# A change to a kernel

A Trainium2 kernel in raw Bass for eight cores. Each change is traced through the code before it is run; then its result is given, and at the end why.

## The inputs

From the reference program:

~~~python
kernel_name = 'mk_sandwich_d1_jaxref_2048_8c7254'
def setup_inputs(seed: int = 0):
    np.random.seed(seed)
    _w = jnp.asarray
    def _L0_attn_setup():
        import jax, jax.numpy as jnp
        import numpy as np
        HIDDEN = 2048
        HEADS = 16
        HEAD_DIM = HIDDEN // HEADS
        NEG = -10000000000.0
        key = jax.random.key(seed)
        k1, k2, k3 = jax.random.split(key, 3)
        x = jax.random.normal(k1, (2, 2048, HIDDEN), dtype=jnp.float32)
        w_qkv = jax.random.normal(k2, (HIDDEN, 3 * HIDDEN), dtype=jnp.float32) / np.sqrt(HIDDEN)
        w_out = jax.random.normal(k3, (HIDDEN, HIDDEN), dtype=jnp.float32) / np.sqrt(HIDDEN)
        return {'x': x, 'w_qkv': w_qkv, 'w_out': w_out}
    _L0_attn_in = _L0_attn_setup()
    def _L0_ffn_setup():
        import jax, jax.numpy as jnp
        import numpy as np
        NUM_EXPERTS = 8
        RANK = 16
        TOP_K = 2
        SCALING = 32.0 / RANK
        IN_F = 2048
        OUT_F = 2048
        key = jax.random.key(seed)
        k1, k2, k3, k4, k5 = jax.random.split(key, 5)
        B, T = (4, 2048)
        x = jax.random.normal(k1, (B, T, IN_F), dtype=jnp.float32)
        bound_w = 1.0 / np.sqrt(IN_F)
        weight = jax.random.uniform(k2, (OUT_F, IN_F), jnp.float32, -bound_w, bound_w)
        lora_A = jax.random.uniform(k3, (NUM_EXPERTS, RANK, IN_F), jnp.float32, -bound_w, bound_w)
        lora_B = 0.02 * jax.random.normal(k4, (NUM_EXPERTS, OUT_F, RANK), dtype=jnp.float32)
        router_w = jax.random.uniform(k5, (NUM_EXPERTS, IN_F), jnp.float32, -bound_w, bound_w)
        return {'x': x, 'weight': weight, 'lora_A': lora_A, 'lora_B': lora_B, 'router_w': router_w}
    _L0_ffn_in = _L0_ffn_setup()
    _d = {
        "L0_attn_x": _L0_attn_in["x"],
        "L0_attn_w_qkv": _L0_attn_in["w_qkv"],
        "L0_attn_w_out": _L0_attn_in["w_out"],
        "L0_ffn_weight": _L0_ffn_in["weight"],
        "L0_ffn_lora_A": _L0_ffn_in["lora_A"],
        "L0_ffn_lora_B": _L0_ffn_in["lora_B"],
        "L0_ffn_router_w": _L0_ffn_in["router_w"],
    }
    _x0 = _d["L0_attn_x"]
    _d["L0_attn_x"] = jax.random.normal(jax.random.fold_in(jax.random.key(seed), 1), (8, 2048, 2048), dtype=_x0.dtype)
    del _x0
    return _d
~~~

## The kernel

This version passes the check below. Parts that the changes do not touch are left out, as marked.

~~~python
import numpy as np
import ml_dtypes
import concourse.bass as bass
import concourse.mybir as mybir
from concourse.bass_utils import run_bass_kernel_spmd
from contextlib import ExitStack
F32 = mybir.dt.float32
BF16 = mybir.dt.bfloat16
AF = mybir.ActivationFunctionType
ALU = mybir.AluOpType
AX = mybir.AxisListType
S = 2048
D = 2048
H = 16
DH = 128
NT = 16
NCH = 16
EXP_BIAS = -20.0
EPS = 1e-5
QSCALE = float(1.0 / np.sqrt(128.0))
UNITS = []
for _b in range(4):
# ... lines 23 to 27 left out
NU = len(UNITS)
AT = {u: i for i, u in enumerate(UNITS)}
# ... lines 30 to 32 left out
RING = 20
def unit_of_tile(x):
    i = 0
    while SC0[i + 1] <= x:
        i += 1
    return i
def score_bank(x):
    return (4, 5)[x % 2] if x >= SC0[NU - 1] else (4, 5, 2)[x % 3]
def score_bank_before(x):
    for y in range(x - 1, max(x - 6, -1), -1):
        if score_bank(y) == score_bank(x):
            return y + 1
    return 0
def av_bank(a):
    return 6 if a >= 4 * (NU - 1) - 1 or a % 2 == 0 else 3
STEPS_UNIT = 12
STEPS_LAST = 12
LN_STEPS = {4: (0, 0), 6: (0, 1), 8: (1, 0), 10: (1, 1)}
def steps(i):
    return STEPS_LAST if i == NU else STEPS_UNIT
def scores_at(i, k):
    if i < 1:
        return []
    n = SC0[i] - SC0[i - 1]
    return [j for j in range(n) if j * 10 // n == k]
def av_at(i, k):
    out = []
    if i >= 2 and k == 0:
        out.append((i - 2, 3))
    if 1 <= i and 9 <= k <= 11:
        out.append((i - 1, k - 9))
    return out
PE_TILES = 8
VW = 144
def build_program():
    nc = bass.Bass("TRN2", target_bir_lowering=False,
                   dynamic_dma_scratch_size=16384)
    x_in = nc.dram_tensor("x", [S, D], F32, kind="ExternalInput").ap()
    wqkv = nc.dram_tensor("wqkv", [H, D, 384], F32, kind="ExternalInput").ap()
    w_out = nc.dram_tensor("w_out", [D, D], F32, kind="ExternalInput").ap()
    weightT = nc.dram_tensor("weightT", [D, D], F32, kind="ExternalInput").ap()
    ra_in = nc.dram_tensor("ra", [D, 136], F32, kind="ExternalInput").ap()
    bflat_in = nc.dram_tensor("bflat", [128, D], F32, kind="ExternalInput").ap()
    out = nc.dram_tensor("out", [S, D], F32, kind="ExternalOutput").ap()
# ... lines 77 to 84 left out
    with ExitStack() as st:
        en = st.enter_context
        def sem(name):
            return nc.alloc_semaphore(name)
        R1 = en(nc.sbuf_tensor("R1", [128, 32768], BF16))
        R2 = en(nc.sbuf_tensor("R2", [128, 32768], BF16))
        R3 = en(nc.sbuf_tensor("R3", [128, 38912], BF16))
        cbuf = en(nc.sbuf_tensor("cbuf", [128, 544], mybir.dt.uint8))
        sst = en(nc.sbuf_tensor("sst", [128, 8 * 32], F32))
        srcp = en(nc.sbuf_tensor("srcp", [128, 4], F32))
        PS = en(nc.psum_tensor("PS", [128, 4096], F32))
# ... lines 96 to 98 left out
        EBIAS = scon[:, 0:1]
        EPSC = scon[:, 1:2]
        wbf = R3[:, 0:12288]
# ... lines 102 to 104 left out
        Vaug = R3[:, 18432:23040]
        expT = R3[:, 23040:33280]
        att = R3[:, 33280:34304]
        xln = R3[:, 34304:38400]
        wT = R3[:, 6144:38912]
        xr = [R3[:, 2048 * s:2048 * s + 2048].bitcast(F32) for s in range(3)]
        xstage = [R2[:, 16384 + 4096 * s:16384 + 4096 * s + 4096].bitcast(F32)
                  for s in range(4)]
# ... lines 113 to 121 left out
        snm = small[:, 32:34]
        x2s = R1[:, 16384:20480].bitcast(F32)
        ost = [R1[:, 20480:24576].bitcast(F32), R1[:, 24576:28672].bitcast(F32)]
        def bank(n, w=512):
            return PS[:, 512 * n:512 * n + w]
        def tbank(n):
            return PS[:, 512 * n:512 * n + 512].bitcast(BF16)
        def xt_bank(g):
            return 7 - g if g < 8 else 7
        def slot(x):
            return expT[:, 512 * (x % RING):512 * (x % RING) + 512]
        ld_const = sem("ld_const")
        ld_x = [sem("ld_x%d" % s) for s in range(4)]
        ld_w = [sem("ld_w0"), sem("ld_w1")]
        ld_wo = [sem("ld_wo%d" % q) for q in range(4)]
        ld_xr = [sem("ld_xr%d" % s) for s in range(3)]
        ld_wt = sem("ld_wt")
        ld_ra = sem("ld_ra")
        ld_b = sem("ld_b")
        st_out = [sem("st_out0"), sem("st_out1")]
        x_stats = sem("x_stats")
        x_aggr = sem("x_aggr")
        x_log = sem("x_log")
        x_rstd = sem("x_rstd")
        xn_done = sem("xn_done")
        xt_done = sem("xt_done")
        xt_copied = sem("xt_copied")
        xd_moved = [sem("xd_moved0"), sem("xd_moved1")]
        ones_set = sem("ones_set")
# ... lines 151 to 161 left out
        wo_dead = sem("wo_dead")
# ... lines 163 to 168 left out
        x2_done = sem("x2_done")
# ... lines 170 to 186 left out
        f_shift = sem("f_shift")
        rs_done = sem("rs_done")
        o_done = sem("o_done")
        last_sum = sem("last_sum")
        last_dve = sem("last_dve")
        last_act = sem("last_act")
        last_pool = sem("last_pool")
        def bn(s, f):
            return sst[:, 32 * s + 6 * f:32 * s + 6 * f + 6]
        def bns(s):
            return sst[:, 32 * s:32 * s + 24]
        def mv(s):
            return sst[:, 32 * s + 24:32 * s + 26]
        def mean(s):
            return sst[:, 32 * s + 24:32 * s + 25]
        def var(s):
            return sst[:, 32 * s + 25:32 * s + 26]
        def lnv(s):
            return sst[:, 32 * s + 26:32 * s + 27]
        def rstd(s):
            return sst[:, 32 * s + 27:32 * s + 28]
        def shift(s):
            return sst[:, 32 * s + 28:32 * s + 29]
        def pair(q):
            return (2, 4, 6)[q % 3]
        def moved(n):
            return 16 * (n // 2 + 1)
        def sp_program(e):
            def load_x(t):
                if t >= 4:
                    e.wait_ge(xn_done, t - 3)
                e.dma_start(out=xstage[t % 4],
                            in_=x_in[128 * t:128 * t + 128, :]
                            ).then_inc(ld_x[t % 4], 16)
            def turn_tokens(t):
                b, o = t // 4, 128 * (t % 4)
                e.wait_ge(xn_done, t + 1)
                e.dma_start(
                    out=R1[:, 8192 * b:8192 * b + 8192]
                    .rearrange("p (c f) -> p c f", f=512)[:, :, o:o + 128],
                    in_=xln[:, 2048 * (t % 2):2048 * (t % 2) + 2048],
                    transpose=True).then_inc(xd_moved[t % 2], 16)
            def turn_v(i):
                h, b = UNITS[i]
                e.wait_ge(qkv_copied, 3 * i + 3)
                if i == 0:
                    e.wait_ge(ones_set, 1)
                if h >= 2:
                    e.wait_ge(av_done, 4 * (AT[(h - 2, 3)] + 1))
                v = 16 * VW * (h % 2) + VW * 4 * b
                e.dma_start(
                    out=Vaug[:, v:v + 4 * VW]
                    .rearrange("p (k f) -> p k f", f=VW)[:, :, 0:128],
                    in_=VTs[:, 512 * (i % 2):512 * (i % 2) + 512],
                    transpose=True).then_inc(v_moved[i % 2], 16)
            def turn_att(i):
                h, b = UNITS[i]
                e.wait_ge(att_done, 4 * i + 4)
                if b >= 2:
                    e.wait_ge(xn_done, NT)
                e.dma_start(
                    out=R2[:].rearrange("p (t f) -> p t f", f=2048)
                    [:, 4 * b:4 * b + 4, 128 * h:128 * h + 128],
                    in_=att[:, 512 * (i % 2):512 * (i % 2) + 512],
                    transpose=True).then_inc(at_moved[i % 2], 16)
            def load_xr(q):
                if q >= 3:
                    e.wait_ge(x2_done, q - 2)
                e.dma_start(out=xr[q % 3],
                            in_=x_in[128 * (q // 2):128 * (q // 2) + 128,
                                     1024 * (q % 2):1024 * (q % 2) + 1024]
                            ).then_inc(ld_xr[q % 3], 16)
            def turn_x2(t):
                e.wait_ge(x2n_done, t + 1)
                if t < 2:
                    e.wait_ge(wo_dead, t + 1)
                else:
                    e.wait_ge(ff_done, 4 * (t - 2) + 4)
                e.dma_start(
                    out=x2T[t % 2].rearrange("p (c f) -> p c f", f=128),
                    in_=xln2[t % 2], transpose=True).then_inc(x2_moved[t % 2], 16)
            def store(t):
                e.wait_ge(o_done, 2 * t + 2)
                e.dma_start(out=out[128 * t:128 * t + 128, :], in_=ost[t % 2]
                            ).then_inc(st_out[t % 2], 16)
            e.dma_start(out=cbuf[:], in_=consts_t.ap()).then_inc(ld_const, 16)
            for t in range(9):
                load_x(t)
            for i in range(NU + 1):
                if i >= 1:
                    turn_v(i - 1)
                if i == NU:
                    e.wait_ge(qkv_done, 3 * (AT[(14, 3)] + 1))
                    for q in range(3):
                        load_xr(q)
                if i >= 2:
                    turn_att(i - 2)
                for t in (5 + 2 * i, 6 + 2 * i):
                    if t + 4 < NT:
                        load_x(t + 4)
                    if PE_TILES <= t < NT:
                        turn_tokens(t)
            turn_att(NU - 1)
            for q in range(3, 2 * NT):
                load_xr(q)
            turn_x2(0)
            turn_x2(1)
            for t in range(1, NT):
                if t + 1 < NT:
                    turn_x2(t + 1)
                store(t - 1)
            for f in (0, 2, 1, 3):
                if f < 2:
                    e.wait_ge(last_dve, f + 1)
                else:
                    e.wait_ge(last_pool, f - 1)
                e.dma_start(out=out[128 * (NT - 1):128 * NT, 512 * f:512 * f + 512],
                            in_=ost[1][:, 512 * f:512 * f + 512]
                            ).then_inc(st_out[1], 16)
            e.wait_ge(st_out[0], 16 * 8)
            e.wait_ge(st_out[1], 16 * 11)
        def pool_program(e):
            for h in range(H):
                p = h % 2
                if h >= 2:
                    e.wait_ge(qkv_done, 3 * (AT[(h - 2, 3)] + 1))
                e.dma_start(
                    out=wbf[:, 6144 * p:6144 * p + 6144]
                    .rearrange("p (x f) -> p x f", f=384),
                    in_=wqkv[h].rearrange("(x p) f -> p x f", p=128)
                ).then_inc(ld_w[p], 16)
            for q in range(4):
                e.wait_ge(qkv_done, 3 * (AT[(15, q)] + 1))
                for f in range(4):
                    e.dma_start(
                        out=R1[:, 8192 * q:8192 * q + 8192]
                        .rearrange("p (x f) -> p x f", f=2048)
                        [:, :, 512 * f:512 * f + 512],
                        in_=w_out[512 * q:512 * q + 512, 512 * f:512 * f + 512]
                        .rearrange("(x p) f -> p x f", p=128)
                    ).then_inc(ld_wo[q], 16)
            for hh in range(2):
                if hh == 0:
                    e.wait_ge(av_done, 4 * NU)
                else:
                    e.wait_ge(at_moved[0], moved(NU - 2))
                    e.wait_ge(at_moved[1], moved(NU - 1))
                for f in range(4):
                    e.dma_start(
                        out=wT[:, 16384 * hh:16384 * hh + 16384]
                        .rearrange("p (x f) -> p x f", f=2048)
                        [:, :, 512 * f:512 * f + 512],
                        in_=weightT[1024 * hh:1024 * hh + 1024,
                                    512 * f:512 * f + 512]
                        .rearrange("(x p) f -> p x f", p=128)
                    ).then_inc(ld_wt, 16)
            e.wait_ge(wo_dead, 1)
            e.dma_start(out=sra.rearrange("p (x f) -> p x f", f=136),
                        in_=ra_in.rearrange("(x p) f -> p x f", p=128)
                        ).then_inc(ld_ra, 16)
            e.wait_ge(x2_moved[0], moved(0))
            for f in range(4):
                e.dma_start(out=sbf[:, 512 * f:512 * f + 512],
                            in_=bflat_in[:, 512 * f:512 * f + 512]
                            ).then_inc(ld_b, 16)
            t = NT - 1
            e.wait_ge(st_out[t % 2], 16 * (t // 2))
            for f in (2, 3):
                e.wait_ge(last_act, f - 1)
                e.tensor_tensor(ost[t % 2][:, 512 * f:512 * f + 512],
                                x2s[:, 512 * f:512 * f + 512],
                                R2[:, 2048 * t + 512 * f:2048 * t + 512 * f + 512],
                                ALU.add).then_inc(last_pool)
        def pe_program(e):
            def token_transposes(g):
                t, f = g // 2, g % 2
                e.wait_ge(xn_done, t + 1)
                if g >= 8:
                    e.wait_ge(xt_copied, g)
                to = tbank(xt_bank(g))
                for j in range(8):
                    c = 2048 * (t % 2) + 1024 * f + 128 * j
                    ins = e.transpose(to[:, 128 * j:128 * j + 128],
                                      xln[:, c:c + 128], sid)
                ins.then_inc(xt_done)
            def project(i, k):
                h, b = UNITS[i]
                m = k // 4
                g = 3 * i + m
                if k == 0:
                    e.wait_ge(ld_w[h % 2], 16 * (h // 2 + 1))
                    if b < 2:
                        e.wait_ge(xt_copied, 8 * b + 8)
                    else:
                        e.wait_ge(xd_moved[0], moved(4 * b + 2 - PE_TILES))
                        e.wait_ge(xd_moved[1], moved(4 * b + 3 - PE_TILES))
                if k % 4 == 0 and g >= 2:
                    e.wait_ge(qkv_copied, g - 1)
                to = bank(g % 2)
                for c in range(4 * (k % 4), 4 * (k % 4) + 4):
                    w = 6144 * (h % 2) + 384 * c + 128 * m
                    x = 8192 * b + 512 * c
                    ins = e.matmul(to, wbf[:, w:w + 128], R1[:, x:x + 512],
                                   start=(c == 0), stop=(c == 15))
                if k % 4 == 3:
                    ins.then_inc(qkv_done)
            def score(i, j):
                h, b = UNITS[i]
                x = SC0[i] + j
                if j == 0:
                    e.wait_ge(qkv_copied, 3 * i + 2)
                before = score_bank_before(x)
                if before:
                    e.wait_ge(exp_done, before)
                o = 128 * max(j - 4 * b, 0)
                kq = 2048 * (h % 2) + 128 * j
                q = 512 * (i % 2)
                e.matmul(bank(score_bank(x))[:, o:512], Kb[:, kq:kq + 128],
                         Qr[:, q + o:q + 512], start=True, stop=True
                         ).then_inc(sc_done)
            def attend(i, u):
                h, b = UNITS[i]
                a = 4 * i + u
                last = 4 * b + u
                e.wait_ge(v_moved[i % 2], moved(i))
                e.wait_ge(exp_done, SC0[i] + last + 1)
                e.wait_ge(mask_done, a + 1)
                if a >= 4 * (NU - 1) - 1:
                    e.wait_ge(att_done, a)
                elif a >= 2:
                    e.wait_ge(att_done, a - 1)
                to = bank(av_bank(a))
                for j in range(last + 1):
                    v = 16 * VW * (h % 2) + VW * j
                    ins = e.matmul(to[:, 0:129],
                                   slot(SC0[i] + j)[:, 128 * u:128 * u + 128],
                                   Vaug[:, v:v + 129],
                                   start=(j == 0), stop=(j == last))
                ins.then_inc(av_done)
            def heads_turned(b):
                n = AT[(15, b)]
                e.wait_ge(at_moved[n % 2], moved(n))
                e.wait_ge(at_moved[(n - 1) % 2], moved(n - 1))
            def out_project(t, c, f):
                return e.matmul(bank(4 * (t % 2) + f),
                                R2[:, 2048 * t + 128 * c:
                                   2048 * t + 128 * c + 128],
                                R1[:, 2048 * c + 512 * f:
                                   2048 * c + 512 * f + 512],
                                start=(c == 0), stop=(c == 15))
# ... lines 437 to 439 left out
            for i in range(NU + 1):
                for k in range(steps(i)):
# ... lines 442 to 449 left out
                        if k % 4 == 0:
                            e.wait_ge(ld_wo[k // 4], 64)
                        for f in range(4):
                            out_project(0, k, f)
                    for j in scores_at(i, k):
                        score(i - 1, j)
                    if i < 2 and k in LN_STEPS:
                        d, f = LN_STEPS[k]
                        token_transposes(2 * (4 + 2 * i + d) + f)
                    for n, u in av_at(i, k):
                        attend(n, u)
            e.wait_ge(exp_done, SC0[NU])
            for c in range(12):
                out_project(1, c, 0)
            attend(NU - 1, 3)
# ... lines 465 to 478 left out
            for t in range(2, NT):
                e.wait_ge(x2_done, 2 * (t - 2) + 2)
                if t % 4 == 0:
                    heads_turned(t // 4)
# ... lines 483 to 487 left out
                else:
                    for c in range(NCH):
                        for f in range(4):
                            ins = out_project(t, c, f)
                            if c == 15:
                                ins.then_inc(op_done)
                        if c in (4, 8):
                            ins.then_inc(wo_dead)
            def feed(t, f):
                q = 2 * t + f // 2
                if f % 2 == 0:
                    if q >= 3:
                        e.wait_ge(o_done, q - 2)
                    elif q >= 1:
                        e.wait_ge(x2_done, 2 * NT)
                to = bank(pair(q) + f % 2)
                for c in range(NCH):
                    if f == 1 and c == 6 and t >= 1:
                        turn_u(t)
                    e.matmul(to, x2T[t % 2][:, 128 * c:128 * c + 128],
                             wT[:, 2048 * c + 512 * f:2048 * c + 512 * f + 512],
                             start=(c == 0), stop=False)
            def route(t):
                if t == 0:
                    e.wait_ge(ld_ra, 16)
                if t >= 1:
                    e.wait_ge(ut_copied, t)
                for c in range(NCH):
                    ins = e.matmul(bank(1)[:, 0:136],
                                   x2T[t % 2][:, 128 * c:128 * c + 128],
                                   sra[:, 136 * c:136 * c + 136],
                                   start=(c == 0), stop=(c == 15))
                ins.then_inc(aux_done)
            def turn_u(t):
                e.wait_ge(u_done, t + 1)
                e.transpose(tbank(1)[:, 0:128], su, sid).then_inc(ut_done)
            def feed_experts(t, f):
                q = 2 * t + f // 2
                e.matmul(bank(pair(q) + f % 2), sut,
                         sbf[:, 512 * f:512 * f + 512],
                         start=False, stop=True).then_inc(ff_done)
# ... lines 529 to 552 left out
        def dve_program(e):
            def x_statistics(t):
                e.wait_ge(ld_x[t % 4], 16 * (t // 4 + 1))
                for f in range(4):
                    ins = e.bn_stats(bn(t % 2, f),
                                     xstage[t % 4][:, 512 * f:512 * f + 512])
                ins.then_inc(x_stats)
                e.wait_ge(x_stats, t + 1)
                e.bn_aggr(mv(t % 2), bns(t % 2)).then_inc(x_aggr)
            def x_norm(t):
                e.wait_ge(x_aggr, t + 1)
                e.wait_ge(x_rstd, t + 1)
                if t >= 2:
                    if t - 2 < PE_TILES:
                        e.wait_ge(xt_done, 2 * (t - 2) + 2)
                    else:
                        e.wait_ge(xd_moved[t % 2], moved(t - 2 - PE_TILES))
                e.tensor_scalar(xln[:, 2048 * (t % 2):2048 * (t % 2) + 2048],
                                xstage[t % 4], mean(t % 2), rstd(t % 2),
                                ALU.subtract, ALU.mult).then_inc(xn_done)
            def copy_projection(i, m):
                h, b = UNITS[i]
                g = 3 * i + m
                e.wait_ge(qkv_done, g + 1)
                if m == 0:
                    if i >= 2:
                        e.wait_ge(sc_done, SC0[i - 1])
                    e.tensor_scalar(Qr[:, 512 * (i % 2):512 * (i % 2) + 512],
                                    bank(g % 2), QSCALE, None, ALU.mult
                                    ).then_inc(qkv_copied)
                elif m == 1:
                    if h >= 2:
                        e.wait_ge(sc_done, SC0[AT[(h - 2, 3)] + 1])
                    k = 2048 * (h % 2) + 512 * b
                    e.tensor_copy(Kb[:, k:k + 512], bank(g % 2)
                                  ).then_inc(qkv_copied)
                else:
                    if i >= 2:
                        e.wait_ge(v_moved[i % 2], moved(i - 2))
                    e.tensor_copy(VTs[:, 512 * (i % 2):512 * (i % 2) + 512],
                                  bank(g % 2)).then_inc(qkv_copied)
            def mask(i, s):
                _, b = UNITS[i]
                x = SC0[i] + 4 * b + s
                e.wait_ge(exp_done, x + 1)
                d = slot(x)[:, 128 * s:128 * s + 128]
                e.tensor_tensor(d, d, stri, ALU.mult).then_inc(mask_done)
            def norm_att(i, u):
                a = 4 * i + u
                r = a % 4
                e.wait_ge(av_done, a + 1)
                e.reciprocal(srcp[:, r:r + 1], bank(av_bank(a))[:, 128:129]
                             ).then_inc(rcp_done)
                e.wait_ge(rcp_done, a + 1)
                if i >= 2:
                    e.wait_ge(at_moved[i % 2], moved(i - 2))
                d = 512 * (i % 2) + 128 * u
                e.tensor_scalar(att[:, d:d + 128], bank(av_bank(a))[:, 0:128],
                                srcp[:, r:r + 1], None, ALU.mult
                                ).then_inc(att_done)
            for t in range(4):
                x_statistics(t)
                x_norm(t)
            e.memset(Vaug, 1.0).then_inc(ones_set)
            x_statistics(4)
            x_norm(4)
            for i in range(NU + 1):
                for k in range(steps(i)):
                    if i < 6 and k == 0:
                        x_statistics(5 + 2 * i)
                    if i < 6 and k == 2:
                        x_norm(5 + 2 * i)
                    if i < 5 and k == 5:
                        x_statistics(6 + 2 * i)
                    if i < 5 and k == 7:
                        x_norm(6 + 2 * i)
                    if i >= 1 and k >= 1:
                        _, b = UNITS[i - 1]
                        for j in scores_at(i, k - 1):
                            if j >= 4 * b:
                                mask(i - 1, j - 4 * b)
                    if i < NU and k % 4 == 3:
                        copy_projection(i, k // 4)
                    for n, u in av_at(i, k):
                        norm_att(n, u)
            norm_att(NU - 1, 3)
            def o_statistics(t):
                s = 2 + t % 2
                for f in range(4):
                    e.wait_ge(op_done, 4 * t + f + 1)
                    ins = e.bn_stats(bn(s, f), bank(4 * (t % 2) + f))
                ins.then_inc(o_stats)
                e.wait_ge(o_stats, t + 1)
                e.bn_aggr(mv(s), bns(s)).then_inc(o_aggr)
                e.wait_ge(o_aggr, t + 1)
                e.wait_ge(o_rstd, t + 1)
                e.tensor_scalar(shift(s), mean(s), rstd(s), -1.0, ALU.mult,
                                ALU.mult).then_inc(o_shift)
            def o_apply(t):
                s = 2 + t % 2
                for hf in range(2):
                    q = 2 * t + hf
                    e.wait_ge(xs_done, q + 1)
                    e.scalar_tensor_tensor(
                        R2[:, 2048 * t + 1024 * hf:2048 * t + 1024 * hf + 1024],
                        bank(4 * (t % 2) + 2 * hf, 1024), rstd(s), xr[q % 3],
                        ALU.mult, ALU.add).then_inc(x2_done)
            def n_statistics(t):
                s = 4 + t % 2
                e.wait_ge(x2_done, 2 * t + 2)
                for f in range(4):
                    ins = e.bn_stats(bn(s, f), R2[:, 2048 * t + 512 * f:
                                                  2048 * t + 512 * f + 512])
                ins.then_inc(n_stats)
                e.wait_ge(n_stats, t + 1)
                e.bn_aggr(mv(s), bns(s)).then_inc(n_aggr)
            def n_norm(t):
                s = 4 + t % 2
                e.wait_ge(n_aggr, t + 1)
                e.wait_ge(n_rstd, t + 1)
                if t < 2:
                    e.wait_ge(wo_dead, t + 1)
                else:
                    e.wait_ge(x2_moved[t % 2], moved(t - 2))
                e.tensor_scalar(xln2[t % 2], R2[:, 2048 * t:2048 * t + 2048],
                                mean(s), rstd(s), ALU.subtract, ALU.mult
                                ).then_inc(x2n_done)
            for t in range(NT):
                if t == NT - 1:
                    n_norm(0)
                    n_norm(1)
                o_statistics(t)
                o_apply(t)
                if t in (6, 7):
                    n_statistics(t - 6)
            def f_statistics(t, f):
                s = 6 + t % 2
                e.wait_ge(ff_done, 4 * t + f + 1)
                ins = e.bn_stats(bn(s, f), bank(pair(2 * t + f // 2) + f % 2))
                if f == 3:
                    ins.then_inc(f_stats)
                    e.wait_ge(f_stats, t + 1)
                    e.bn_aggr(mv(s), bns(s)).then_inc(f_aggr)
            def f_shifts(t):
                s = 6 + t % 2
                e.wait_ge(f_aggr, t + 1)
                e.wait_ge(f_rstd, t + 1)
                e.tensor_scalar(shift(s), mean(s), rstd(s), -1.0, ALU.mult,
                                ALU.mult).then_inc(f_shift)
            def f_apply(t):
                s = 6 + t % 2
                if t >= 2:
                    e.wait_ge(st_out[t % 2], 16 * (t // 2))
                for hf in range(2):
                    e.wait_ge(rs_done, 2 * t + hf + 1)
                    e.scalar_tensor_tensor(
                        ost[t % 2][:, 1024 * hf:1024 * hf + 1024],
                        bank(pair(2 * t + hf), 1024), rstd(s),
                        x2s[:, 1024 * hf:1024 * hf + 1024],
                        ALU.mult, ALU.add).then_inc(o_done)
            def route(t):
                e.wait_ge(aux_done, t + 1)
                e.max(stop8, bank(1)[:, 0:8]).then_inc(rt_step)
                e.wait_ge(rt_step, 7 * t + 1)
                e.tensor_scalar(snm[:, 0:1], stop8[:, 0:1], -1.0, None,
                                ALU.mult).then_inc(rt_step)
                e.tensor_scalar(ssel, bank(1)[:, 0:8], stop8[:, 1:2], None,
                                ALU.is_ge).then_inc(rt_step)
            def weigh(t):
                e.wait_ge(rt_step, 7 * t + 3)
                e.wait_ge(e8_done, t + 1)
                e.tensor_tensor(sw8, se8, ssel, ALU.mult).then_inc(rt_step)
                e.wait_ge(rt_step, 7 * t + 4)
                e.reduce_sum(snm[:, 1:2], sw8, axis=AX.X).then_inc(rt_step)
# ... lines 727 to 734 left out
                e.tensor_tensor(
                    su.rearrange("p (e r) -> p e r", r=16),
                    bank(1)[:, 8:136].rearrange("p (e r) -> p e r", r=16),
                    sw8.unsqueeze(2).broadcast_to([128, 8, 16]),
                    ALU.mult).then_inc(u_done)
            e.wait_ge(op_done, 4 * NT)
            for t in range(NT):
# ... lines 742 to 754 left out
                if t + 2 < NT:
                    n_norm(t + 2)
            f_statistics(NT - 1, 2)
            f_statistics(NT - 1, 3)
            f_shifts(NT - 1)
            t = NT - 1
            e.wait_ge(f_shift, NT)
            e.wait_ge(st_out[t % 2], 16 * (t // 2))
            for f in range(2):
                e.scalar_tensor_tensor(
                    ost[t % 2][:, 512 * f:512 * f + 512],
                    bank(pair(2 * t) + f), rstd(6 + t % 2),
                    R2[:, 2048 * t + 512 * f:2048 * t + 512 * f + 512],
                    ALU.mult, ALU.add).then_inc(last_sum)
            for f in range(2):
                d = ost[t % 2][:, 512 * f:512 * f + 512]
                e.wait_ge(last_sum, f + 1)
                e.tensor_scalar(d, d, shift(6 + t % 2), None, ALU.add
                                ).then_inc(last_dve)
        def act_program(e):
            def x_root(t):
                s = t % 2
                e.wait_ge(x_aggr, t + 1)
                e.activation(lnv(s), var(s), AF.Ln, bias=EPSC, scale=1.0
                             ).then_inc(x_log)
                e.wait_ge(x_log, t + 1)
                e.activation(rstd(s), lnv(s), AF.Exp, scale=-0.5
                             ).then_inc(x_rstd)
            def copy_tokens(g):
                t, f = g // 2, g % 2
                b, o = t // 4, 128 * (t % 4)
                e.wait_ge(xt_done, g + 1)
                e.activation(
                    R1[:, 8192 * b:8192 * b + 8192]
                    .rearrange("p (c f) -> p c f", f=512)
                    [:, 8 * f:8 * f + 8, o:o + 128],
                    tbank(xt_bank(g)).rearrange("p (c f) -> p c f", f=128),
                    AF.Copy).then_inc(xt_copied)
            def exponential(i, j):
                _, b = UNITS[i]
                x = SC0[i] + j
                e.wait_ge(sc_done, x + 1)
                if x >= RING:
                    e.wait_ge(av_done, 4 * (unit_of_tile(x - RING) + 1))
                o = 128 * max(j - 4 * b, 0)
                e.activation(slot(x)[:, o:512], bank(score_bank(x))[:, o:512],
                             AF.Exp, bias=EBIAS, scale=1.0).then_inc(exp_done)
            e.wait_ge(ld_const, 16)
            for t in range(4):
                x_root(t)
                copy_tokens(2 * t)
                copy_tokens(2 * t + 1)
            x_root(4)
            for i in range(NU + 1):
                for k in range(steps(i)):
                    for j in scores_at(i, k):
                        exponential(i - 1, j)
                    if i < 6 and k == 1:
                        x_root(5 + 2 * i)
                    if i < 5 and k == 6:
                        x_root(6 + 2 * i)
                    if i < 2 and k in LN_STEPS:
                        d, f = LN_STEPS[k]
                        copy_tokens(2 * (4 + 2 * i + d) + f)
            def o_root(t):
                s = 2 + t % 2
                e.wait_ge(o_aggr, t + 1)
                e.activation(lnv(s), var(s), AF.Ln, bias=EPSC, scale=1.0
                             ).then_inc(o_log)
                e.wait_ge(o_log, t + 1)
                e.activation(rstd(s), lnv(s), AF.Exp, scale=-0.5
                             ).then_inc(o_rstd)
            def n_root(t):
                s = 4 + t % 2
                e.wait_ge(n_aggr, t + 1)
                e.activation(lnv(s), var(s), AF.Ln, bias=EPSC, scale=1.0
                             ).then_inc(n_log)
                e.wait_ge(n_log, t + 1)
                e.activation(rstd(s), lnv(s), AF.Exp, scale=-0.5
                             ).then_inc(n_rstd)
            def f_root(t):
                s = 6 + t % 2
                e.wait_ge(f_aggr, t + 1)
                e.activation(lnv(s), var(s), AF.Ln, bias=EPSC, scale=1.0
                             ).then_inc(f_log)
                e.wait_ge(f_log, t + 1)
                e.activation(rstd(s), lnv(s), AF.Exp, scale=-0.5
                             ).then_inc(f_rstd)
            def shift_x(t):
                for hf in range(2):
                    q = 2 * t + hf
                    e.wait_ge(ld_xr[q % 3], 16 * (q // 3 + 1))
                    e.wait_ge(o_shift, t + 1)
                    e.activation(xr[q % 3], xr[q % 3], AF.Identity,
                                 bias=shift(2 + t % 2), scale=1.0
                                 ).then_inc(xs_done)
            def shift_x2(t):
                for hf in range(2):
                    e.wait_ge(f_shift, t + 1)
                    if t >= 1:
                        e.wait_ge(o_done, 2 * (t - 1) + hf + 1)
                    e.activation(x2s[:, 1024 * hf:1024 * hf + 1024],
                                 R2[:, 2048 * t + 1024 * hf:
                                    2048 * t + 1024 * hf + 1024],
                                 AF.Identity, bias=shift(6 + t % 2), scale=1.0
                                 ).then_inc(rs_done)
# ... lines 861 to 866 left out
            for t in range(NT):
# ... lines 868 to 870 left out
                e.activation(se8, bank(1)[:, 0:8], AF.Exp, bias=snm[:, 0:1],
                             scale=1.0).then_inc(e8_done)
                if t >= 1:
                    shift_x2(t - 1)
# ... lines 875 to 877 left out
                if t + 2 < NT:
                    n_root(t + 2)
            f_root(NT - 1)
            t = NT - 1
            e.wait_ge(f_shift, NT)
            e.wait_ge(o_done, 2 * t)
            for f in (2, 3):
                e.activation(x2s[:, 512 * f:512 * f + 512],
                             bank(pair(2 * t + 1) + f - 2), AF.Identity,
                             bias=shift(6 + t % 2), scale=rstd(6 + t % 2)
                             ).then_inc(last_act)
        with nc.Block() as block:
            block.sync(sp_program)
            block.gpsimd(pool_program)
            block.vector(dve_program)
            block.scalar(act_program)
            block.tensor(pe_program)
    return nc
_NC_CACHE = {}
def _get_program():
    if "p" not in _NC_CACHE:
        _NC_CACHE["p"] = build_program()
    return _NC_CACHE["p"]
# ... lines 901 to 910 left out
        np.asarray(L0_ffn_lora_A, np.float32).reshape(128, D).T], axis=1))
# ... lines 912 to 924 left out
~~~

## The check

Each version is built for the chip and then run in the instruction-level simulator with its race detector on. The run must end, and the outputs must be finite and agree with the reference within bounds. A version can fail by a data race, a semaphore race, a deadlock, NaN or inf, wrong values, a read of memory that it has not written, or a refusal by the build. The simulator fills memory that was never written with NaN and refuses most reads of bytes that still belong to an earlier tile.

## Change 1, to the kernel above

~~~diff
--- before.py
+++ after.py
@@ -47,7 +47,13 @@
     return 6 if a >= 4 * (NU - 1) - 1 or a % 2 == 0 else 3
 STEPS_UNIT = 12
 STEPS_LAST = 12
-LN_STEPS = {4: (0, 0), 6: (0, 1), 8: (1, 0), 10: (1, 1)}
+LN_STEPS = {1: (4, 0), 2: (4, 1), 4: (5, 0), 5: (5, 1),
+            7: (6, 0), 8: (6, 1), 10: (7, 0), 11: (7, 1)}
+X_STATS = {(0, 4): 5, (1, 3): 6, (1, 7): 7}
+X_NORM = {(0, 6): 5, (1, 5): 6, (1, 9): 7}
+for _i in range(2, 6):
+    X_STATS[_i, 0], X_STATS[_i, 5] = 2 * _i + 4, 2 * _i + 5
+    X_NORM[_i, 2], X_NORM[_i, 7] = 2 * _i + 4, 2 * _i + 5
 def steps(i):
     return STEPS_LAST if i == NU else STEPS_UNIT
 def scores_at(i, k):
@@ -127,12 +133,12 @@
         def tbank(n):
             return PS[:, 512 * n:512 * n + 512].bitcast(BF16)
         def xt_bank(g):
-            return 7 - g if g < 8 else 7
+            return (7, 6, 5, 4, 3, 2, 7, 6)[g] if g < 8 else 7
         def slot(x):
             return expT[:, 512 * (x % RING):512 * (x % RING) + 512]
         ld_const = sem("ld_const")
         ld_x = [sem("ld_x%d" % s) for s in range(4)]
-        ld_w = [sem("ld_w0"), sem("ld_w1")]
+        ld_w = [[sem("ld_wa0"), sem("ld_wa1")], [sem("ld_wb0"), sem("ld_wb1")]]
         ld_wo = [sem("ld_wo%d" % q) for q in range(4)]
         ld_xr = [sem("ld_xr%d" % s) for s in range(3)]
         ld_wt = sem("ld_wt")
@@ -190,7 +196,6 @@
         last_sum = sem("last_sum")
         last_dve = sem("last_dve")
         last_act = sem("last_act")
-        last_pool = sem("last_pool")
         def bn(s, f):
             return sst[:, 32 * s + 6 * f:32 * s + 6 * f + 6]
         def bns(s):
@@ -214,13 +219,13 @@
         def sp_program(e):
             def load_x(t):
                 if t >= 4:
-                    e.wait_ge(xn_done, t - 3)
+                    e.wait_ge(xn_done, 2 * (t - 3))
                 e.dma_start(out=xstage[t % 4],
-                            in_=x_in[128 * t:128 * t + 128, :]
-                            ).then_inc(ld_x[t % 4], 16)
+                            in_=x_in[128 * t:128 * t + 128, :],
+                            max_dma_last_dim=2048).then_inc(ld_x[t % 4], 16)
             def turn_tokens(t):
                 b, o = t // 4, 128 * (t % 4)
-                e.wait_ge(xn_done, t + 1)
+                e.wait_ge(xn_done, 2 * t + 2)
                 e.dma_start(
                     out=R1[:, 8192 * b:8192 * b + 8192]
                     .rearrange("p (c f) -> p c f", f=512)[:, :, o:o + 128],
@@ -243,7 +248,7 @@
                 h, b = UNITS[i]
                 e.wait_ge(att_done, 4 * i + 4)
                 if b >= 2:
-                    e.wait_ge(xn_done, NT)
+                    e.wait_ge(xn_done, 2 * NT)
                 e.dma_start(
                     out=R2[:].rearrange("p (t f) -> p t f", f=2048)
                     [:, 4 * b:4 * b + 4, 128 * h:128 * h + 128],
@@ -270,7 +275,9 @@
                 e.dma_start(out=out[128 * t:128 * t + 128, :], in_=ost[t % 2]
                             ).then_inc(st_out[t % 2], 16)
             e.dma_start(out=cbuf[:], in_=consts_t.ap()).then_inc(ld_const, 16)
-            for t in range(9):
+            for t in range(8):
+                if t == 6:
+                    e.wait_ge(ld_w[0][1], 16)
                 load_x(t)
             for i in range(NU + 1):
                 if i >= 1:
@@ -281,25 +288,26 @@
                         load_xr(q)
                 if i >= 2:
                     turn_att(i - 2)
-                for t in (5 + 2 * i, 6 + 2 * i):
+                for t in (4 + 2 * i, 5 + 2 * i):
+                    if PE_TILES <= t < NT:
+                        turn_tokens(t)
                     if t + 4 < NT:
                         load_x(t + 4)
-                    if PE_TILES <= t < NT:
-                        turn_tokens(t)
             turn_att(NU - 1)
-            for q in range(3, 2 * NT):
+            for q in range(3, 2 * NT - 1):
                 load_xr(q)
             turn_x2(0)
+            load_xr(2 * NT - 1)
             turn_x2(1)
             for t in range(1, NT):
                 if t + 1 < NT:
                     turn_x2(t + 1)
                 store(t - 1)
-            for f in (0, 2, 1, 3):
-                if f < 2:
-                    e.wait_ge(last_dve, f + 1)
+            for f in range(4):
+                if f < 3:
+                    e.wait_ge(last_act, f + 2)
                 else:
-                    e.wait_ge(last_pool, f - 1)
+                    e.wait_ge(last_dve, 1)
                 e.dma_start(out=out[128 * (NT - 1):128 * NT, 512 * f:512 * f + 512],
                             in_=ost[1][:, 512 * f:512 * f + 512]
                             ).then_inc(st_out[1], 16)
@@ -308,13 +316,17 @@
         def pool_program(e):
             for h in range(H):
                 p = h % 2
+                if h == 1:
+                    e.wait_ge(ld_x[3], 16)
                 if h >= 2:
                     e.wait_ge(qkv_done, 3 * (AT[(h - 2, 3)] + 1))
-                e.dma_start(
-                    out=wbf[:, 6144 * p:6144 * p + 6144]
-                    .rearrange("p (x f) -> p x f", f=384),
-                    in_=wqkv[h].rearrange("(x p) f -> p x f", p=128)
-                ).then_inc(ld_w[p], 16)
+                for hh in range(2):
+                    e.dma_start(
+                        out=wbf[:, 6144 * p + 3072 * hh:6144 * p + 3072 * hh + 3072]
+                        .rearrange("p (x f) -> p x f", f=384),
+                        in_=wqkv[h, 1024 * hh:1024 * hh + 1024, :]
+                        .rearrange("(x p) f -> p x f", p=128)
+                    ).then_inc(ld_w[hh][p], 16)
             for q in range(4):
                 e.wait_ge(qkv_done, 3 * (AT[(15, q)] + 1))
                 for f in range(4):
@@ -340,7 +352,7 @@
                                     512 * f:512 * f + 512]
                         .rearrange("(x p) f -> p x f", p=128)
                     ).then_inc(ld_wt, 16)
-            e.wait_ge(wo_dead, 1)
+            e.wait_ge(wo_dead, 2)
             e.dma_start(out=sra.rearrange("p (x f) -> p x f", f=136),
                         in_=ra_in.rearrange("(x p) f -> p x f", p=128)
                         ).then_inc(ld_ra, 16)
@@ -349,20 +361,14 @@
                 e.dma_start(out=sbf[:, 512 * f:512 * f + 512],
                             in_=bflat_in[:, 512 * f:512 * f + 512]
                             ).then_inc(ld_b, 16)
-            t = NT - 1
-            e.wait_ge(st_out[t % 2], 16 * (t // 2))
-            for f in (2, 3):
-                e.wait_ge(last_act, f - 1)
-                e.tensor_tensor(ost[t % 2][:, 512 * f:512 * f + 512],
-                                x2s[:, 512 * f:512 * f + 512],
-                                R2[:, 2048 * t + 512 * f:2048 * t + 512 * f + 512],
-                                ALU.add).then_inc(last_pool)
         def pe_program(e):
             def token_transposes(g):
                 t, f = g // 2, g % 2
-                e.wait_ge(xn_done, t + 1)
+                e.wait_ge(xn_done, g + 1)
                 if g >= 8:
                     e.wait_ge(xt_copied, g)
+                elif g >= 6:
+                    e.wait_ge(xt_copied, g - 5)
                 to = tbank(xt_bank(g))
                 for j in range(8):
                     c = 2048 * (t % 2) + 1024 * f + 128 * j
@@ -374,12 +380,16 @@
                 m = k // 4
                 g = 3 * i + m
                 if k == 0:
-                    e.wait_ge(ld_w[h % 2], 16 * (h // 2 + 1))
+                    e.wait_ge(ld_w[0][h % 2], 16 * (h // 2 + 1))
                     if b < 2:
-                        e.wait_ge(xt_copied, 8 * b + 8)
+                        e.wait_ge(xt_copied, 8 * b + 7)
                     else:
                         e.wait_ge(xd_moved[0], moved(4 * b + 2 - PE_TILES))
                         e.wait_ge(xd_moved[1], moved(4 * b + 3 - PE_TILES))
+                if k == 2:
+                    e.wait_ge(ld_w[1][h % 2], 16 * (h // 2 + 1))
+                    if b < 2:
+                        e.wait_ge(xt_copied, 8 * b + 8)
                 if k % 4 == 0 and g >= 2:
                     e.wait_ge(qkv_copied, g - 1)
                 to = bank(g % 2)
@@ -453,9 +463,9 @@
                             out_project(0, k, f)
                     for j in scores_at(i, k):
                         score(i - 1, j)
-                    if i < 2 and k in LN_STEPS:
-                        d, f = LN_STEPS[k]
-                        token_transposes(2 * (4 + 2 * i + d) + f)
+                    if i == 1 and k in LN_STEPS:
+                        t, f = LN_STEPS[k]
+                        token_transposes(2 * t + f)
                     for n, u in av_at(i, k):
                         attend(n, u)
             e.wait_ge(exp_done, SC0[NU])
@@ -491,15 +501,15 @@
                             ins = out_project(t, c, f)
                             if c == 15:
                                 ins.then_inc(op_done)
-                        if c in (4, 8):
+                        if c in (1, 6):
                             ins.then_inc(wo_dead)
             def feed(t, f):
                 q = 2 * t + f // 2
                 if f % 2 == 0:
                     if q >= 3:
                         e.wait_ge(o_done, q - 2)
-                    elif q >= 1:
-                        e.wait_ge(x2_done, 2 * NT)
+                    else:
+                        e.wait_ge(x2_done, 2 * NT - 2 if q == 0 else 2 * NT)
                 to = bank(pair(q) + f % 2)
                 for c in range(NCH):
                     if f == 1 and c == 6 and t >= 1:
@@ -567,9 +577,12 @@
                         e.wait_ge(xt_done, 2 * (t - 2) + 2)
                     else:
                         e.wait_ge(xd_moved[t % 2], moved(t - 2 - PE_TILES))
-                e.tensor_scalar(xln[:, 2048 * (t % 2):2048 * (t % 2) + 2048],
-                                xstage[t % 4], mean(t % 2), rstd(t % 2),
-                                ALU.subtract, ALU.mult).then_inc(xn_done)
+                for f in range(2):
+                    d = 2048 * (t % 2) + 1024 * f
+                    e.tensor_scalar(xln[:, d:d + 1024],
+                                    xstage[t % 4][:, 1024 * f:1024 * f + 1024],
+                                    mean(t % 2), rstd(t % 2),
+                                    ALU.subtract, ALU.mult).then_inc(xn_done)
             def copy_projection(i, m):
                 h, b = UNITS[i]
                 g = 3 * i + m
@@ -610,22 +623,19 @@
                 e.tensor_scalar(att[:, d:d + 128], bank(av_bank(a))[:, 0:128],
                                 srcp[:, r:r + 1], None, ALU.mult
                                 ).then_inc(att_done)
+            e.memset(Vaug.rearrange("p (k f) -> p k f", f=VW)[:, :, 128:129], 1.0
+                     ).then_inc(ones_set)
             for t in range(4):
                 x_statistics(t)
                 x_norm(t)
-            e.memset(Vaug, 1.0).then_inc(ones_set)
             x_statistics(4)
             x_norm(4)
             for i in range(NU + 1):
                 for k in range(steps(i)):
-                    if i < 6 and k == 0:
-                        x_statistics(5 + 2 * i)
-                    if i < 6 and k == 2:
-                        x_norm(5 + 2 * i)
-                    if i < 5 and k == 5:
-                        x_statistics(6 + 2 * i)
-                    if i < 5 and k == 7:
-                        x_norm(6 + 2 * i)
+                    if (i, k) in X_STATS and i >= 2:
+                        x_statistics(X_STATS[i, k])
+                    if (i, k) in X_NORM and i >= 2:
+                        x_norm(X_NORM[i, k])
                     if i >= 1 and k >= 1:
                         _, b = UNITS[i - 1]
                         for j in scores_at(i, k - 1):
@@ -633,6 +643,10 @@
                                 mask(i - 1, j - 4 * b)
                     if i < NU and k % 4 == 3:
                         copy_projection(i, k // 4)
+                    if (i, k) in X_STATS and i < 2:
+                        x_statistics(X_STATS[i, k])
+                    if (i, k) in X_NORM and i < 2:
+                        x_norm(X_NORM[i, k])
                     for n, u in av_at(i, k):
                         norm_att(n, u)
             norm_att(NU - 1, 3)
@@ -679,9 +693,10 @@
                                 ).then_inc(x2n_done)
             for t in range(NT):
                 if t == NT - 1:
-                    n_norm(0)
                     n_norm(1)
                 o_statistics(t)
+                if t == NT - 2:
+                    n_norm(0)
                 o_apply(t)
                 if t in (6, 7):
                     n_statistics(t - 6)
@@ -760,17 +775,16 @@
             t = NT - 1
             e.wait_ge(f_shift, NT)
             e.wait_ge(st_out[t % 2], 16 * (t // 2))
-            for f in range(2):
+            for f in range(3):
                 e.scalar_tensor_tensor(
                     ost[t % 2][:, 512 * f:512 * f + 512],
-                    bank(pair(2 * t) + f), rstd(6 + t % 2),
+                    bank(pair(2 * t + f // 2) + f % 2), rstd(6 + t % 2),
                     R2[:, 2048 * t + 512 * f:2048 * t + 512 * f + 512],
                     ALU.mult, ALU.add).then_inc(last_sum)
-            for f in range(2):
-                d = ost[t % 2][:, 512 * f:512 * f + 512]
-                e.wait_ge(last_sum, f + 1)
-                e.tensor_scalar(d, d, shift(6 + t % 2), None, ALU.add
-                                ).then_inc(last_dve)
+            e.wait_ge(last_act, 1)
+            e.tensor_tensor(ost[t % 2][:, 1536:2048], x2s[:, 1536:2048],
+                            R2[:, 2048 * t + 1536:2048 * t + 2048],
+                            ALU.add).then_inc(last_dve)
         def act_program(e):
             def x_root(t):
                 s = t % 2
@@ -809,13 +823,11 @@
                 for k in range(steps(i)):
                     for j in scores_at(i, k):
                         exponential(i - 1, j)
-                    if i < 6 and k == 1:
-                        x_root(5 + 2 * i)
-                    if i < 5 and k == 6:
-                        x_root(6 + 2 * i)
-                    if i < 2 and k in LN_STEPS:
-                        d, f = LN_STEPS[k]
-                        copy_tokens(2 * (4 + 2 * i + d) + f)
+                    if i == 1 and k in LN_STEPS:
+                        t, f = LN_STEPS[k]
+                        copy_tokens(2 * t + f)
+                    if (i, k) in X_STATS:
+                        x_root(X_STATS[i, k])
             def o_root(t):
                 s = 2 + t % 2
                 e.wait_ge(o_aggr, t + 1)
@@ -881,10 +893,13 @@
             t = NT - 1
             e.wait_ge(f_shift, NT)
             e.wait_ge(o_done, 2 * t)
-            for f in (2, 3):
-                e.activation(x2s[:, 512 * f:512 * f + 512],
-                             bank(pair(2 * t + 1) + f - 2), AF.Identity,
-                             bias=shift(6 + t % 2), scale=rstd(6 + t % 2)
+            e.activation(x2s[:, 1536:2048], bank(pair(2 * t + 1) + 1), AF.Identity,
+                         bias=shift(6 + t % 2), scale=rstd(6 + t % 2)
+                         ).then_inc(last_act)
+            for f in range(3):
+                d = ost[t % 2][:, 512 * f:512 * f + 512]
+                e.wait_ge(last_sum, f + 1)
+                e.activation(d, d, AF.Identity, bias=shift(6 + t % 2), scale=1.0
                              ).then_inc(last_act)
         with nc.Block() as block:
             block.sync(sp_program)
~~~

### Trace

**Step 1. The diff, hunk by hunk.**
- Schedules: `LN_STEPS` puts tiles 4..7 in slot i=1. `X_STATS`/`X_NORM` place statistics and norms.
- `xt_bank`: g 0..7 use banks 7,6,5,4,3,2,7,6.
- `ld_w` becomes four semaphores; `last_pool` goes.
- SP: `xn_done` waits are doubled, `load_x` gets `max_dma_last_dim=2048`, 8 loads are issued first with a wait on `ld_w[0][1]`, turn and load swap, `load_xr(31)` moves behind `turn_x2(0)`, and the final stores change.
- Pool: weights load in halves, h=1 waits on `ld_x[3]`, `sra` waits `wo_dead` 2, and the tail adds go.
- PE: transposes wait per half, `project` waits at k=0 and k=2, `wo_dead` rises at c=1 and c=6, `feed` waits for q=0.
- DVE: norm in halves, a narrow memset of `Vaug`, `n_norm(0)` inside t=14, a new tail. ACT: new root positions and tail.

**Step 2. Transpose banks.** g=6 reuses bank 7 after `xt_copied` 1, and g=7 reuses bank 6 after 2. Those are the copies of g=0 and g=1. g=8 takes bank 7 after 8 copies. Projections use banks 0 and 1, which no transpose now touches, so `xt_copied` 7 is enough bankwise. The first score (bank 4) and first attend (bank 6) follow PE's k=2 wait for 8.

**Step 3. Does `project` read uncopied columns?** k=0,1 read c 0..7. After 7 copies (b=0) g=6, the low half of tile 3, is in; g=7 fills only c 8..15, first read at k=2 behind 8. For b=1 the values are 15 and 16. Weight half 0 fills offsets 0..3071, which is c 0..7 at 384 each; half 1 is waited for at k=2. Each parity's value is 16*(h//2+1), and the refill waits for `qkv_done` of the head's last unit.

**Step 4. `xn_done` counts.** Two per tile. `load_x(4)` waits 2, `load_x(9)` waits 12 (tile 5), `load_x(15)` waits 24 (tile 11). `turn_tokens(8)` waits 18. Transposes wait g+1, exactly the half that they read. `turn_att` waits 32. The overwrite of `xln` by tile 6 waits `xt_done` 10, both halves of tile 4.

**Step 5. A cycle between SP and Pool?** Pool's h=1 waits `ld_x[3]` 16, supplied by `load_x(3)`, issued unconditionally. SP waits `ld_w[0][1]` 16 only before `load_x(6)`. No cycle. The next increment on `ld_x[3]` is `load_x(7)`, issued after that SP wait and so after Pool passed its own. The next on `ld_w[0][1]` is h=3, which needs projections of late tokens. Neither wait can be met by a wrong increment.

**Step 6. Slots i=0 and 1 by hand.** Tile 5: DVE statistics at (0,4), ACT root at (0,4), norm at (0,6) behind `xt_done` 8. At i=1, g=8,9 go at k=1,2 and g=10,11 at k=4,5. Tile 6: statistics after the k=3 projection copy, ACT root at k=3, norm at k=5 needing g=9, transposes at k=7,8. Tile 7: statistics and root at k=7, norm at k=9 needing g=11, transposes at k=10,11. ACT at k=7 copies g=12 before the root, and g=12 needs tile 6's norm, not tile 7's. At k=9 DVE norms tile 7 before `norm_att(0,0)`, so PE's k=10 transpose does not depend on a later attend. SP clears `load_x(9)` after (0,6), then `turn_v(0)` after (0,11), which feeds the k=9 attend. No loop closes.

**Step 7. Middle and last token slots.** i=2: norms 8 and 9 at k=2,7; SP turns both. i=3: norm 10 needs `xd_moved[0]` 16. Tiles 10 and 11 are turned in SP's i=3. The printed pair waits (`AT[(15, b)]` and `n - 1`) fit two units per block; the `UNITS` lines are left out. `project` for block 2 then waits 32 and 32, and block 3 waits 64 and 64 after i=5 turns 14 and 15. Counts meet exactly.

**Step 8. `Vaug`.** The memset writes column 128 of 32 blocks. The transposing DMA writes 0..127; `attend` reads `v:v+129`. Columns 129..143 are never read. SP carries `ones_set` into the first `v_moved`.

**Step 9. Does `n_norm(0)` at t=14 deadlock?** It waits `wo_dead` 1, raised by the c-outer pass. The branch condition is left out, but the dead signal fits only the last tile. Tile 15's PE pass needs `x2_done` 28, tile 13 applied, which DVE did before. It uses banks 4..7 and does not need `o_apply(14)`. `load_xr(30)` needs 28. `load_xr(31)` sits behind `x2n_done` 1, then needs 29 from the first half of `o_apply(14)`. Open.

**Step 10. Is R1 dead early enough?** c≤1 frees 0:4096, and c≤6 frees 0:14336. The addresses of `xln2`, `x2T`, `sra` and `sbf` are left out. First pair: 2·2048 = 4096 elements. Adding `sra` 2176, `sbf` 2048 and the second pair 4096 gives 12416, under 14336. The Pool wait moved to 2 fits this. Nothing printed contradicts it; a residual risk stays.

**Step 11. `feed`.** q=0 uses banks 2,3, last read in tile 14's apply; `x2_done` 30 covers it. q=1,2 use banks 4..7, covered by 32.

**Step 12. Tail.** DVE sums f=0..2 from banks 2,3,4 into `ost[1]`, raising `last_sum`. ACT reads bank 5 into `x2s[1536:2048]` after `o_done` 30, so tile 14's reads are over; different banks avoid the collision that the Trainium skill's PSUM page describes. ACT then adds the shift in place after `last_sum` 1,2,3, giving `last_act` 2,3,4, which SP waits as f+2. DVE adds x2 to the fourth part after `last_act` 1. Formula: rstd·y + shift + x2 in all four. `st_out[1]` ends at 7+4=11 increments of 16. Step 9 closes here too: nothing upstream of `wo_dead` 1 waits on `x2n_done`.

**Step 13. Weighing.** The Trainium skill does not say what `max_dma_last_dim` does; 2048 equals the row length in elements. No failure was found. The riskiest access is `n_norm(0)` and `turn_x2(0)` writing R1 after only c≤1, ordered by `wait_ge(wo_dead, t + 1)` with its layout unseen. The forecast is that the version passes.

Verdict before the run: it passes the check (chance of passing: 87 in 100).

### Result

The version passed the check. It also gave the right result on a Trainium2 chip.

## Why change 1 passed

A near version failed with a data race:

~~~text
PsumBankConflict: PSUM bank conflict (core 0): PE WRITE(PS) and the earlier DVE READ(PS) both use PSUM bank 2, partitions 0-31, and nothing orders them: the earlier instruction is DVE instruction #1204 and engine PE is only synchronized with DVE instructions through #1202.
[cut]
~~~

From that version to this one:

~~~diff
--- before.py
+++ after.py
@@ -509,6 +509,6 @@
                     if q >= 3:
                         e.wait_ge(o_done, q - 2)
-                    elif q >= 1:
-                        e.wait_ge(x2_done, 2 * NT)
+                    else:
+                        e.wait_ge(x2_done, 2 * NT - 2 if q == 0 else 2 * NT)
                 to = bank(pair(q) + f % 2)
                 for c in range(NCH):
~~~

The easiest place to break was PSUM bank 2, where the first feed-forward matmul follows tile 14's last read. `o_apply(14)` reads banks 2 and 3 in its second half. `feed(0, 0)` writes `bank(pair(0))`, which is bank 2.

The old kernel needed no wait for q = 0. `n_norm(0)` stood at `t == NT - 1`, after `o_apply(14)`, so the chain `x2n_done`, `turn_x2(0)`, `x2_moved` carried the order to PE (the wait before `feed` is left out; likely). Change 1 puts `n_norm(0)` before `o_apply(14)`, and the chain no longer covers those reads.

The new line `e.wait_ge(x2_done, 2 * NT - 2 if q == 0 else 2 * NT)` restores it. Its value is 30, which the second half of `o_apply(14)` raises.

The near version had only `elif q >= 1`. Its message names PE's write and DVE's read of bank 2, with PE synchronized through #1202 and the read at #1204. Likely #1202 is `n_norm(0)` and #1204 the second half of `o_apply(14)`.

The deciding rule comes from the message and from the PSUM skill page: two engines on one bank and quadrant must be ordered.

The trace in hindsight. The forecast was right. Step 11 decided it: banks 2 and 3, last read by tile 14, covered by `x2_done` 30. The trace did not say that moving `n_norm(0)` removed the old order, and step 13 ranked the R1 write above bank 2. Step 10 rests on left-out addresses, step 7 on a guess at `UNITS`, step 9 on a left-out branch condition. The pass settles, for the checker and by right output on the chip, the R1 layout doubt and the open `max_dma_last_dim`; the simulated run ended, so the cycle asked about in step 9 does not exist.

To carry over. When an instruction whose semaphore starts a chain to another engine is moved ahead of PSUM reads, list the reads that the chain used to cover, and check that the later writer of that bank has its own wait with the right count.
